# A change to a kernel

A Trainium2 kernel in raw Bass. Each change is traced through the code before it is run; then its result is given, and at the end why.

## The inputs

From the reference program:

~~~python
kernel_name = 'mk_flamingo_gated_d1_seqx_r4_00dab9'
~~~

The reference program's inputs, by name, type and shape:

~~~text
x: float32 [4, 512, 512]
ctx_512: float32 [4, 512, 128]
g_xattn: float32 [1]
g_ffn: float32 [1]
L0_xattn_Wq: float32 [512, 512]
L0_xattn_Wkv_expand: float32 [1024, 128]
L0_xattn_Wout: float32 [512, 512]
L0_ffn_w_gating: float32 [2, 512, 2048]
L0_ffn_w_linear: float32 [2048, 512]
~~~

## The kernel

This version passes the check below. Parts that the changes do not touch are left out, as marked.

~~~python
from contextlib import ExitStack
from itertools import count
import concourse.bass as bass
from concourse import mybir
F32 = mybir.dt.float32
F32R = mybir.dt.float32r
F16 = mybir.dt.float16
BF16 = mybir.dt.bfloat16
FP8 = mybir.dt.float8e4
U16 = mybir.dt.uint16
ALU = mybir.AluOpType
ACT = mybir.ActivationFunctionType
AX = mybir.AxisListType
P = 128
HEADS_IN_GROUP = 4
HD = P // HEADS_IN_GROUP
PARTS = 3 * HD
STACK = PARTS + 2
W_SCALE = -(2.0**-20)
A_SCALE = 2.0**-8
EPS = 1e-5
# ... lines 22 to 30 stand in the diff
    L = ctxT.shape[1]
    F = w_linear.shape[0]
    TT = S // P
    KD = D // P
    GROUPS = D // P
    FT = F // P
    SCALE = float(HD) ** -0.5
    assert L == P and S == 512 and D == 512 and TT == 4 and GROUPS == 4
    MAX_UNITS = [(q, h, 2) for q in (0, 1) for h in (0, 2)] + [(q, h, 1) for q in (2, 3) for h in range(4)]
    NM = len(MAX_UNITS)
    FULL_RATE = 256
    def number(n, g):
        return GROUPS * n + g
    def stack_turn(n, g):
        return 2 * n + g // 2 + 1
# ... lines 46 to 63 stand in the diff
        return c % 3 == 2
    with ExitStack() as stack:
        def sb(name, shape, dt):
            return stack.enter_context(nc.sbuf_tensor(name, shape, dt))
        def sem(name):
            return stack.enter_context(nc.semaphore(name))
# ... lines 70 to 73 left out
        w_down = sb("w_down", [P, FT, D], BF16)
# ... lines 75 to 78 left out
        x_tile = [sb(f"x_tile{i}", [P, D], F32) for i in range(2)]
        hT_hi, hT_lo = (sb(f"hT_{s}", [P, KD, S], F32R) for s in ("hi", "lo"))
        ctx_raw = sb("ctx_raw", [P, S], F32)
        ctx_hi, ctx_lo = (sb(f"ctx_{s}", [P, S], F32R) for s in ("hi", "lo"))
        k_part = [sb(f"k_part_{s}", [P, S], F32R) for s in ("hi", "lo")]
        q_stack = [sb(f"q_stack{i}", [P, HEADS_IN_GROUP, S], F32R) for i in range(2)]
        k_stack = [sb(f"k_stack{i}", [P, HEADS_IN_GROUP, S], F32R) for i in range(2)]
# ... lines 86 to 89 left out
        row_max = sb("row_max", [P, TT * HEADS_IN_GROUP], F32)
        neg_hi, neg_lo = (sb(f"neg_{s}", [TT * HEADS_IN_GROUP, P], F32R) for s in ("hi", "lo"))
        att = sb("att", [P, S], F32)
        attT_hi, attT_lo = (sb(f"attT_{s}", [P, GROUPS, S], F32R) for s in ("hi", "lo"))
        h2T = att[:, :].bitcast(FP8).rearrange("p (k t) -> p k t", k=KD)
        aT = big[:, :].bitcast(F16).rearrange("p (j t) -> p j t", j=FT)
        q_part = [sb(f"q_part_{s}", [P, S], F32R) for s in ("hi", "lo")]
        gelu, y_bf = ([half[:, 256 * i:256 * i + 256].bitcast(BF16) for i in range(2)] for half in q_part)
        w_raw = [x_res[:, i, :] for i in range(TT)]
        w_raw += [w_down[:, 8 + 2 * i:10 + 2 * i, :].rearrange("p j f -> p (j f)").bitcast(F32) for i in range(4)]
# ... lines 100 to 105 stand in the diff
        ones = sb("ones", [P, HD], F32)
        gate_raw = sb("gate_raw", [P, 2], F32)
        gate = sb("gate", [P, 2], F32)
# ... lines 109 to 113 left out
        psum = [stack.enter_context(nc.psum_tensor(f"scoresT{i}", [P, 2, 512], F32)) for i in range(2)]
        work = [stack.enter_context(nc.psum_tensor(f"work{i}", [P, 512], F32)) for i in range(2)]
# ... lines 116 to 118 left out
        consts_ready = sem("consts_ready")
        const_step = sem("const_step")
        ones_ready = sem("ones_ready")
        gates_in = sem("gates_in")
        gates_ready = sem("gates_ready")
# ... lines 124 to 130 stand in the diff
        conv_step_dve = sem("conv_step_dve")
        conv_step_pool = sem("conv_step_pool")
        conv_dve = sem("conv_dve")
        conv_pool = sem("conv_pool")
        x_in = [sem(f"x_in{i}") for i in range(2)]
        x_res_in = sem("x_res_in")
        ctx_in = sem("ctx_in")
        ctx_hi_ready, ctx_lo_ready = sem("ctx_hi_ready"), sem("ctx_lo_ready")
        ln1_moments, ln1_rstd, h1_ready = sem("ln1_moments"), sem("ln1_rstd"), sem("h1_ready")
        h1T_ps, hT_hi_ready, hT_lo_ready = sem("h1T_ps"), sem("hT_hi_ready"), sem("hT_lo_ready")
        k_ps, k_hi_ready, k_lo_ready = sem("k_ps"), sem("k_hi_ready"), sem("k_lo_ready")
        q_ps, q_hi_ready, q_lo_ready = sem("q_ps"), sem("q_hi_ready"), sem("q_lo_ready")
        k_stacked = [sem(f"k_stacked{i}") for i in range(2)]
        q_stacked = [sem(f"q_stacked{i}") for i in range(2)]
        rows_stacked = [sem(f"rows_stacked{i}") for i in range(2)]
        v_ps, v_ready = sem("v_ps"), sem("v_ready")
        max_ps, max_ready, maxT_ps, neg_ready = sem("max_ps"), sem("max_ready"), sem("maxT_ps"), sem("neg_ready")
        scores_ps, exp_ready, tri_ready = sem("scores_ps"), sem("exp_ready"), sem("tri_ready")
        pv_done, inverse_ready, att_ready = sem("pv_done"), sem("inverse_ready"), sem("att_ready")
        attT_hi_ready, attT_lo_ready = sem("attT_hi_ready"), sem("attT_lo_ready")
        proj_ps, x2_ready = sem("proj_ps"), sem("x2_ready")
        ln2_moments, ln2_rstd, h2_ready = sem("ln2_moments"), sem("ln2_rstd"), sem("h2_ready")
        h2T_ps, h2T_ready = sem("h2T_ps"), sem("h2T_ready")
        gate_ps, ff1_ps, gelu_ready, act_ready = sem("gate_ps"), sem("ff1_ps"), sem("gelu_ready"), sem("act_ready")
        y_ps, y_ready, out_ready, out_stored = sem("y_ps"), sem("y_ready"), sem("out_ready"), sem("out_stored")
        block = stack.enter_context(nc.Block())
        held_values = count()
        def wait_apart(queue, semaphore, value):
            if not isinstance(value, int):
                with queue.register(f"{semaphore.name}_{next(held_values)}") as held:
                    queue.reg_mov(held, value)
                    queue.wait_ge(consts_ready, 3)
                    queue.wait_ge(semaphore, held)
                return
            queue.wait_ge(consts_ready, 3)
            queue.wait_ge(semaphore, value)
        def round_chunk(engine, queue, c, step, done):
            kind, a, k, m = chunks[c]
            dst = w_up[:, k, a, 512 * m:512 * m + 512] if kind == "gating" else w_down[:, a, :]
            before = converted_by_dve(c) if is_dve_chunk(c) else c + 1 - converted_by_dve(c)
            raw = w_raw[ring_place(c)]
# ... lines 172 to 183 stand in the diff
                   else w_linear[P * a:P * a + P, :])
            engine.dma_start(w_raw[ring_place(c)], src).then_inc(chunk_in[ring_place(c)], 16)
        @block.sync
        def _(sp):
            def load_x_tile(n, tt):
                sp.dma_start(x_tile[tt % 2][:, :],
                             x[bass.ds(n, 1), P * tt:P * tt + P, :].rearrange("a p d -> (a p) d")
                             ).then_inc(x_in[tt % 2], 16)
            def load_ctx(n):
                sp.dma_start(ctx_raw[:, :], ctxT[bass.ds(n, 1), :, :].rearrange("a p s -> (a p) s")
                             ).then_inc(ctx_in, 16)
            def load_x_res(n):
                sp.dma_start(x_res[:, :, :], x[bass.ds(n, 1), :, :].rearrange("a (t p) d -> (a p) t d", p=P)
                             ).then_inc(x_res_in, 16)
            def to_stack(dst, part, src, done):
                sp.dma_start(dst[HD * part:HD * part + HD, :, :].bitcast(F32), src[:, :].bitcast(F32)
                             ).then_inc(done, 16)
            def stack_keys(n, g):
                dst, done = k_stack[g % 2], k_stacked[g % 2]
                sp.wait_ge(k_hi_ready, number(n, g) + 1)
                to_stack(dst, 0, k_part[0], done)
                to_stack(dst, 1, k_part[0], done)
                sp.wait_ge(k_lo_ready, number(n, g) + 1)
                to_stack(dst, 2, k_part[1], done)
            def stack_queries(n, g):
                dst, done = q_stack[g % 2], q_stacked[g % 2]
                sp.wait_ge(q_hi_ready, number(n, g) + 1)
                to_stack(dst, 0, q_part[0], done)
                to_stack(dst, 2, q_part[0], done)
                sp.wait_ge(q_lo_ready, number(n, g) + 1)
                to_stack(dst, 1, q_part[1], done)
            def stack_rows(n, g):
                for i, part in enumerate((neg_hi, neg_lo)):
                    sp.wait_ge(neg_ready, 2 * number(n, g) + 1 + i)
                    sp.dma_start(q_stack[g % 2][PARTS + i:PARTS + i + 1, :, :].bitcast(F32), part[:, :].bitcast(F32)
# ... lines 219 to 222 left out
            sp.dma_start(wkv_raw, wkvT[:, :]).then_inc(wkv_in, 16)
            sp.dma_start(wq_raw.rearrange("p (k o) -> p k o", k=KD), wqT.rearrange("(k p) o -> p k o", p=P)
                         ).then_inc(wq_in, 16)
            for i, g_in in enumerate((g_xattn, g_ffn)):
                sp.dma_start(gate_raw[:, i:i + 1], g_in.rearrange("(o a) -> o a", o=1).broadcast_to([P, 1])
                             ).then_inc(gates_in, 16)
            for tt in (2, 3):
                sp.wait_ge(h1T_ps, tt - 1)
                load_x_tile(0, tt)
            for c in range(RING - 2):
                if c == RING // 2:
                    sp.wait_ge(w_lo_ready, 1)
                load_chunk(sp, c)
            sp.dma_start(wo_raw.rearrange("p (k o) -> p k o", k=KD), woT.rearrange("(k p) o -> p k o", p=P)
# ... lines 237 to 242 left out
            def batch(n, last):
                first = isinstance(n, int) and n == 0
                if not first:
                    wait_apart(sp, out_stored, 64 * n)
                    load_x_res(n)
                if not last:
                    sp.wait_ge(h2T_ps, TT * n)
                    load_x_tile(n + 1, 0)
                    load_x_tile(n + 1, 1)
                    sp.wait_ge(ctx_lo_ready, n + 1)
                    load_ctx(n + 1)
                for g in range(GROUPS):
                    if g == 1 and not last:
                        for tt in (2, 3):
                            sp.wait_ge(h1T_ps, TT * (n + 1) + tt - 1)
                            load_x_tile(n + 1, tt)
                    if g < 2 or not last:
                        wait_apart(sp, scores_ps, 8 * number(n, g + 1))
                        stack_keys(n, g + 2)
                        stack_queries(n, g + 2)
# ... lines 263 to 271 stand in the diff
                                 x_res[:, tt, :]).then_inc(out_stored, 16)
            batch(0, False)
            with sp.Fori(1, B - 1) as n:
                batch(n, False)
            batch(B - 1, True)
            sp.wait_ge(out_stored, 64 * B)
        @block.tensor
        def _(pe):
            def three_products(dst, pairs, first=True, final=True):
                terms = [(a, b) for s_hi, s_lo, m_hi, m_lo in pairs for a, b in
                         ((s_hi, m_hi), (s_hi, m_lo), (s_lo, m_hi))]
                for i, (a, b) in enumerate(terms):
                    last = nc.tensor.matmul(dst, a, b, start=(first and i == 0),
                                            stop=(final and i == len(terms) - 1))
                return last
            def transpose_h1(n, tt):
                pe.wait_ge(h1_ready, TT * n + tt + 1)
                for k in range(KD):
                    last = nc.tensor.transpose(work[tt % 2][:, P * k:P * k + P], x_tile[tt % 2][:, P * k:P * k + P],
                                               ident[:, :])
                last.then_inc(h1T_ps, 1)
            def project_keys(n, g):
                if g % GROUPS == 0:
                    pe.wait_ge(ctx_hi_ready, n + g // GROUPS + 1)
                    pe.wait_ge(ctx_lo_ready, n + g // GROUPS + 1)
                f = slice(P * (g % GROUPS), P * (g % GROUPS) + P)
                three_products(work[0][:, :], [(wkv_hi[:, f], wkv_lo[:, f], ctx_hi[:, :], ctx_lo[:, :])]
                               ).then_inc(k_ps, 1)
            def project_queries(n, g):
                if g % GROUPS == 0:
                    pe.wait_ge(hT_hi_ready, TT * (n + g // GROUPS + 1))
                    pe.wait_ge(hT_lo_ready, TT * (n + g // GROUPS + 1))
                f = slice(P * (g % GROUPS), P * (g % GROUPS) + P)
                three_products(work[1][:, :], [(wq_hi[:, k, f], wq_lo[:, k, f], hT_hi[:, k, :], hT_lo[:, k, :])
                                               for k in range(KD)]).then_inc(q_ps, 1)
            def project_values(n, tt):
                t = slice(P * tt, P * tt + P)
                three_products(work[tt % 2][:, :],
                               [(ctx_hi[:, t], ctx_lo[:, t], wkv_hi[:, D:2 * D], wkv_lo[:, D:2 * D])]
                               ).then_inc(v_ps, 1)
            def max_unit(n, g, u):
                if u == 0:
                    pe.wait_ge(k_stacked[g % 2], 48 * stack_turn(n, g))
                    pe.wait_ge(q_stacked[g % 2], 48 * stack_turn(n, g))
                if u >= 2:
                    pe.wait_ge(max_ready, NM * number(n, g) + u - 1)
# ... lines 318 to 320 left out
                for i in range(count):
                    dst = work[u % 2][:, width * i:width * i + width]
                    nc.tensor.matmul(dst, q_stack[g % 2][0:PARTS, h0 + i, P * tt:P * tt + P],
                                     k_stack[g % 2][0:PARTS, h0 + i, 0:width], start=True, stop=False)
                    last = nc.tensor.matmul(dst[:, keys - P:keys], ident_bf[:, :], mask_bf[:, :],
                                            start=False, stop=True)
# ... lines 327 to 333 stand in the diff
                if kt == 0 and pair == 0:
                    pe.wait_ge(rows_stacked[g % 2], 32 * stack_turn(n, g))
                if kt == 0 and g == 0:
                    pe.wait_ge(act_ready, 2 * FT * n)
                else:
                    pe.wait_ge(exp_ready, unit - 1)
                for i in range(2):
                    h = 2 * pair + i
                    width = max(S - P * kt, FULL_RATE)
                    last = nc.tensor.matmul(psum[pair][:, i, S - width:S],
# ... lines 344 to 346 left out
            def values_unit(n, g, kt):
                pe.wait_ge(tri_ready, TT * number(n, g) + kt + 1)
                if kt == 0 and g == 0:
                    pe.wait_ge(v_ready, TT * (n + 1))
                    pe.wait_ge(h2T_ready, TT * n)
                elif kt == 0:
                    pe.wait_ge(att_ready, number(n, g))
                for dst, is_sum in ((ps_att, False), (ps_sum, True)):
                    for h in range(HEADS_IN_GROUP):
                        r = slice(HD * h, HD * h + HD)
                        c = HD * (HEADS_IN_GROUP * g + h)
                        last = nc.tensor.matmul(dst[r, P * kt:S], ones[:, :] if is_sum else values[:, kt, c:c + HD],
# ... lines 359 to 361 left out
            def project_out(n, tt, groups):
# ... lines 363 to 365 left out
                last = three_products(work[tt % 2][:, :],
                                      [(attT_hi[:, g, t], attT_lo[:, g, t], wo_hi[:, g, :], wo_lo[:, g, :])
                                       for g in groups], groups[0] == 0, groups[-1] == GROUPS - 1)
                if groups[-1] == GROUPS - 1:
                    last.then_inc(proj_ps, 1)
            def transpose_h2(n, tt):
# ... lines 372 to 374 left out
                else:
                    pe.wait_ge(h2T_ready, TT * n + tt - 1)
                for k in range(KD):
                    last = nc.tensor.transpose(ps_h2T[tt % 2][:, P * k:P * k + P],
# ... lines 379 to 389 stand in the diff
                        last = nc.tensor.matmul(psum[i][:, j % 2, :], w_up[:, k, i, P * j:P * j + P], h2T[:, k, :],
                                                start=(k == 0), stop=(k == KD - 1))
                    last.then_inc(ready, 1)
            def down(n, tt):
# ... lines 394 to 399 stand in the diff
            def slot(n, g, order):
                for what in order:
                    kind, arg = what[0], what[1:]
                    if kind == "S":
                        scores_unit(n, g, int(arg[0]), int(arg[1]))
                    elif kind == "V":
                        values_unit(n, g, int(arg))
                    elif kind == "M":
                        u = int(arg)
                        if u == 0 and g == 1 and "H0" in order:
                            pe.wait_ge(hT_lo_ready, TT * (n + 1) + 1)
                        elif u == 1 and g == 1 and "H0" in order:
                            pe.wait_ge(hT_lo_ready, TT * (n + 1) + 2)
                        elif u == 0 and "K" in order:
# ... lines 414 to 421 stand in the diff
                    elif kind == "H":
                        tt = int(arg)
                        if tt == 0:
# ... lines 425 to 452 stand in the diff
            for tt in range(TT):
                if tt >= 2:
                    pe.wait_ge(hT_lo_ready, tt - 1)
# ... lines 456 to 464 left out
            for tt in range(TT):
                if tt == 0:
                    pe.wait_ge(k_lo_ready, 1)
                elif tt == 1:
                    pe.wait_ge(q_lo_ready, 1)
# ... lines 470 to 472 left out
            for u in range(NM):
                if u < 2:
                    pe.wait_ge(v_ready, 3 + u)
# ... lines 476 to 482 stand in the diff
            def batch(n, last):
                slot(n, 0, SLOT)
                slot(n, 1, SLOT if last else SLOT_1)
                slot(n, 2, [s for s in SLOT if s not in ("K", "Q")] if last else SLOT_2)
                slot(n, 3, [s for s in SLOT_3 if s[0] in "SV"] if last else SLOT_3)
# ... lines 488 to 495 stand in the diff
                for tt in (2, 3):
                    pe.wait_ge(x2_ready, TT * n + tt - 1)
                    project_out(n, tt, range(GROUPS))
                    transpose_h2(n, tt - 2)
                if not last:
# ... lines 501 to 511 stand in the diff
                    if tt >= 2:
                        pe.wait_ge(y_ready, TT * n + tt - 1)
                    elif not last:
# ... lines 515 to 521 left out
        def _(act):
            def copy(dst, src, done):
                nc.scalar.activation(dst, src, ACT.Copy).then_inc(done, 1)
            def split_ctx(n):
                act.wait_ge(ctx_in, 16 * (n + 1))
                copy(ctx_hi[:, :], ctx_raw[:, :], ctx_hi_ready)
            def hT_tile(n, tt):
                act.wait_ge(h1T_ps, TT * n + tt + 1)
                copy(hT_hi[:, :, P * tt:P * tt + P], work[tt % 2][:, :].rearrange("p (k t) -> p k t", k=KD),
                     hT_hi_ready)
            def keys_hi(n, g):
                act.wait_ge(k_ps, number(n, g) + 1)
                if g >= 1:
                    act.wait_ge(k_stacked[(g - 1) % 2], 48 * stack_turn(n, g - 1))
                copy(k_part[0][:, :], work[0][:, :], k_hi_ready)
            def queries_hi(n, g):
                act.wait_ge(q_ps, number(n, g) + 1)
                if g >= 1:
                    act.wait_ge(q_stacked[(g - 1) % 2], 48 * stack_turn(n, g - 1))
                if g == 2:
                    act.wait_ge(out_ready, TT * n)
                copy(q_part[0][:, :], work[1][:, :], q_hi_ready)
            def values_tile(n, tt):
                act.wait_ge(v_ps, TT * n + tt + 1)
                copy(values[:, tt, :], work[tt % 2][:, :], v_ready)
            def exp_unit(n, g, kt, pair):
# ... lines 548 to 551 left out
                nc.scalar.activation(probs[kt % 2][:, 2 * pair:2 * pair + 2, 0:q], psum[pair][:, :, P * kt:S],
                                     ACT.Exp, scale=SCALE).then_inc(exp_ready, 1)
# ... lines 554 to 556 left out
            def h2T_tile(n, tt):
                wait_apart(act, h2T_ps, TT * n + tt + 1)
                nc.scalar.activation(h2T[:, :, P * tt:P * tt + P], ps_h2T[tt % 2][:, :].rearrange("p (k t) -> p k t", k=KD),
                                     ACT.Copy, saturate=False).then_inc(h2T_ready, 1)
            def scale_chunk(group, u):
                if (group, u) not in chunk_after_unit:
                    return
                c = chunk_after_unit[group, u]
# ... lines 565 to 582 stand in the diff
                    hT_tile(n + 1, 3)
                first = isinstance(n, int) and n == 0
                if first:
                    scale_chunk(g + 1, -2)
                if g < 2 or not last:
                    keys_hi(n, g + 2)
                if first:
                    scale_chunk(g + 1, -1)
                if g < 2 or (g == 3 and not last):
                    queries_hi(n, g + 2)
                for kt in range(TT):
                    for pair in range(2):
                        exp_unit(n, g, kt, pair)
                        if first and kt >= 1:
                            for u in UNITS_AFTER[kt, pair]:
                                scale_chunk(g + 1, u)
# ... lines 599 to 617 left out
            scale_chunk(0, -2)
            keys_hi(0, 0)
            scale_chunk(0, -1)
# ... lines 621 to 623 left out
            for u in range(NM):
                scale_chunk(0, u)
# ... lines 626 to 629 left out
            def batch(n, last):
                for g in range(GROUPS):
# ... lines 632 to 636 left out
                attT_part(n, GROUPS - 1)
# ... lines 638 to 644 left out
                for j in range(FT):
                    if j == 0 and not last:
                        wait_apart(act, q_stacked[1], 48 * stack_turn(n, 5))
                    act.wait_ge(gate_ps, FT * n + j + 1)
                    if j >= 2:
# ... lines 650 to 655 stand in the diff
                    if tt >= 2:
                        act.wait_ge(out_ready, TT * n + tt - 1)
                    nc.scalar.activation(y_bf[tt % 2], work[tt % 2][:, :], ACT.Copy,
                                         scale=1.0 / (W_SCALE * A_SCALE)).then_inc(y_ready, 1)
# ... lines 660 to 664 left out
        def _(dve):
            def subtract(dst, a, b, done):
                nc.vector.tensor_tensor(dst, a, b, ALU.subtract).then_inc(done, 1)
            def statistics(src, i, made, before):
                nc.vector.bn_stats(stats[:, i, :], src).then_inc(made, 1)
                wait_apart(dve, made, 2 * before + 1)
                nc.vector.bn_aggr(moments[:, i, :], stats[:, i, :]).then_inc(made, 1)
            def normal(src, dst, i, rstd_made, done, before):
                dve.wait_ge(rstd_made, 2 * before + 2)
                nc.vector.tensor_scalar(dst, src, moments[:, i, 0:1], rstd[:, i:i + 1], ALU.subtract, ALU.mult
                                        ).then_inc(done, 1)
            def statistics_1(n, tt):
                dve.wait_ge(x_in[tt % 2], 16 * (2 * n + tt // 2 + 1))
                statistics(x_tile[tt % 2][:, :], tt % 2, ln1_moments, TT * n + tt)
            def normal_1(n, tt):
                normal(x_tile[tt % 2][:, :], x_tile[tt % 2][:, :], tt % 2, ln1_rstd, h1_ready, TT * n + tt)
            def hT_low(n, tt):
                dve.wait_ge(hT_hi_ready, TT * n + tt + 1)
                t = slice(P * tt, P * tt + P)
                subtract(hT_lo[:, :, t], work[tt % 2][:, :].rearrange("p (k t) -> p k t", k=KD),
                         hT_hi[:, :, t].bitcast(F32), hT_lo_ready)
            def keys_low(n, g):
                dve.wait_ge(k_hi_ready, number(n, g) + 1)
                subtract(k_part[1][:, :], work[0][:, :], k_part[0][:, :].bitcast(F32), k_lo_ready)
            def queries_low(n, g):
                dve.wait_ge(q_hi_ready, number(n, g) + 1)
                subtract(q_part[1][:, :], work[1][:, :], q_part[0][:, :].bitcast(F32), q_lo_ready)
            def max_unit(n, g, u):
# ... lines 693 to 695 left out
                if u == 0 and not (isinstance(n, int) and n == 0 and g == 0):
                    dve.wait_ge(maxT_ps, number(n, g))
                dve.wait_ge(max_ps, NM * number(n, g) + u + 1)
                nc.vector.reduce_max(row_max[:, :].rearrange("p (h t) -> p h t", t=TT)[:, h0:h0 + count, tt],
# ... lines 700 to 706 stand in the diff
                nc.vector.tensor_scalar(neg_hi[:, :], src, -1.0, None, ALU.mult).then_inc(neg_ready, 1)
                dve.wait_ge(neg_ready, 2 * number(n, g) + 1)
                nc.vector.scalar_tensor_tensor(out=neg_lo[:, :], in0=src, scalar=-1.0, in1=neg_hi[:, :].bitcast(F32),
                                               op0=ALU.mult, op1=ALU.subtract).then_inc(neg_ready, 1)
# ... lines 711 to 716 left out
            def add_attention(n, tt):
# ... lines 718 to 720 left out
                nc.vector.scalar_tensor_tensor(out=x_res[:, tt, :], in0=work[tt % 2][:, :], scalar=gate[:, 0:1],
                                               in1=x_res[:, tt, :], op0=ALU.mult, op1=ALU.add).then_inc(x2_ready, 1)
# ... lines 723 to 725 left out
            def normal_2(n, tt):
                if tt >= 2:
                    dve.wait_ge(h2T_ps, TT * n + tt - 1)
                normal(x_res[:, tt, :], x_tile[tt % 2][:, :], tt % 2, ln2_rstd, h2_ready, TT * n + tt)
            def activations(n, j):
                dve.wait_ge(ff1_ps, FT * n + j + 1)
                dve.wait_ge(gelu_ready, FT * n + j + 1)
                nc.vector.scalar_tensor_tensor(out=aT[:, j, :], in0=psum[1][:, j % 2, :], scalar=A_SCALE / W_SCALE,
                                               in1=gelu[j % 2], op0=ALU.mult, op1=ALU.mult).then_inc(act_ready, 1)
                dve.wait_ge(act_ready, 2 * (FT * n + j) + 1)
                bits = aT[:, j, :].bitcast(U16)
                nc.vector.tensor_scalar(bits, bits, BITS_MAGIC, BITS_MAGIC, ALU.add, ALU.subtract
                                        ).then_inc(act_ready, 1)
            def prepare_chunk(group, u):
# ... lines 740 to 746 stand in the diff
                if before >= 0 and is_dve_chunk(before):
# ... lines 748 to 760 stand in the diff
            for tt in (0, 1):
                statistics_1(0, tt)
            for tt in (0, 1):
                normal_1(0, tt)
            dve.wait_ge(w_hi_ready, 1)
            subtract(wkv_lo[:, :], wkv_raw, wkv_hi[:, :].bitcast(F32), w_lo_ready)
            hT_low(0, 0)
            hT_low(0, 1)
# ... lines 769 to 773 left out
            subtract(wq_lo[:, :, :].rearrange("p k o -> p (k o)"), wq_raw,
                     wq_hi[:, :, :].rearrange("p k o -> p (k o)").bitcast(F32), w_lo_ready)
            hT_low(0, 2)
            hT_low(0, 3)
            prepare_chunk(0, -2)
            keys_low(0, 0)
            prepare_chunk(0, -1)
            queries_low(0, 0)
            for u in range(NM):
                max_unit(0, 0, u)
                prepare_chunk(0, u)
            negated_max(0, 0)
            dve.wait_ge(w_hi_ready, 3)
            subtract(wo_lo[:, :, :].rearrange("p k o -> p (k o)"), wo_raw,
                     wo_hi[:, :, :].rearrange("p k o -> p (k o)").bitcast(F32), w_lo_ready)
            keys_low(0, 1)
# ... lines 790 to 798 stand in the diff
                if g < 2 or not last:
                    keys_low(n, g + 2)
                if first:
                    prepare_chunk(g + 1, -1)
                if g < 2 or not last:
                    queries_low(n, g + 2)
                if g == 1 and not last:
                    hT_low(n + 1, 0)
                    hT_low(n + 1, 1)
                for u in range(NM):
                    if g < 3 or not last:
                        max_unit(n, g + 1, u)
                    if first:
                        prepare_chunk(g + 1, u)
                    for i, u_stats, u_normal in ((0, 2, 5), (1, 6, 9)):
                        if u == u_stats and prepare:
                            statistics_1(n + 1, 2 * g + i)
                        elif u == u_normal and prepare:
# ... lines 817 to 822 stand in the diff
                    slot(n, g, last)
                for first in (0, 2):
                    for tt in (first, first + 1):
                        add_attention(n, tt)
                        statistics_2(n, tt)
                    for tt in (first, first + 1):
# ... lines 829 to 834 stand in the diff
                                                   in1=x_res[:, tt, :], op0=ALU.mult, op1=ALU.add
                                                   ).then_inc(out_ready, 1)
            dve.wait_ge(gates_ready, 1)
# ... lines 838 to 842 left out
        def _(pool):
            def ctx_low(n):
                pool.wait_ge(ctx_hi_ready, n + 1)
                nc.gpsimd.tensor_tensor(ctx_lo[:, :], ctx_raw[:, :], ctx_hi[:, :].bitcast(F32), ALU.subtract
                                        ).then_inc(ctx_lo_ready, 1)
            def inverse_deviation(moments_made, rstd_made, n, tt):
                one = rstd[:, tt % 2:tt % 2 + 1]
                wait_apart(pool, moments_made, 2 * (TT * n + tt) + 2)
                nc.gpsimd.tensor_scalar(one, moments[:, tt % 2, 1:2], EPS, None, ALU.add).then_inc(rstd_made, 1)
                pool.wait_ge(rstd_made, 2 * (TT * n + tt) + 1)
                nc.gpsimd.tensor_tensor(one, one, minus_half[:, :], ALU.pow).then_inc(rstd_made, 1)
            def attT_low(n, g):
                pool.wait_ge(attT_hi_ready, number(n, g) + 1)
                nc.gpsimd.tensor_tensor(attT_lo[:, g, :], att[:, :], attT_hi[:, g, :].bitcast(F32), ALU.subtract
                                        ).then_inc(attT_lo_ready, 1)
            nc.gpsimd.memset(ident[:, :], 0.0).then_inc(const_step, 1)
# ... lines 859 to 862 left out
            nc.gpsimd.affine_select(out=ident[:, :], in_=ident[:, :], compare_op=ALU.not_equal, fill=1.0, base=0,
# ... lines 864 to 867 left out
            nc.gpsimd.tensor_copy(ident_bf[:, :], ident[:, :]).then_inc(consts_ready, 1)
# ... lines 869 to 873 left out
            def convert_chunks(group, units):
                for u in units:
                    if (group, u) in chunk_after_unit and not is_dve_chunk(chunk_after_unit[group, u]):
                        round_chunk(nc.gpsimd, pool, chunk_after_unit[group, u], conv_step_pool, conv_pool)
            convert_chunks(0, range(-2, NM))
            def batch(n, last):
                first = isinstance(n, int) and n == 0
                for g in range(GROUPS):
                    if first:
                        convert_chunks(g + 1, (-2, -1))
                    for kt in range(TT):
                        wait_apart(pool, exp_ready, 8 * number(n, g) + 2 * kt + 2)
                        tile = probs[kt % 2][:, :, 0:P]
                        nc.gpsimd.affine_select(out=tile, in_=tile, compare_op=ALU.is_ge, fill=0.0, base=0,
                                                pattern=[[0, HEADS_IN_GROUP], [1, P]], channel_multiplier=-1
# ... lines 889 to 891 left out
                        if first:
                            convert_chunks(g + 1, ((0, 1), (2, 3, 4), (5, 6, 7), range(8, NM))[kt])
                        if g == 1 and kt == 1 and not last:
                            ctx_low(n + 1)
                        if g < 2 and kt in (1, 2) and not last:
                            inverse_deviation(ln1_moments, ln1_rstd, n + 1, 2 * g + kt - 1)
# ... lines 898 to 903 stand in the diff
            batch(B - 1, True)
def kernel(x, ctx_512, g_xattn, g_ffn, L0_xattn_Wq, L0_xattn_Wkv_expand, L0_xattn_Wout, L0_ffn_w_gating,
           L0_ffn_w_linear):
# ... lines 907 to 910 left out
    def interleave(w):
        rows, cols = w.shape
        w = w.reshape(rows, cols // P, HEADS_IN_GROUP, HD)
        return w.transpose(0, 1, 3, 2).reshape(rows, cols)
    wkvT = _np.asarray(L0_xattn_Wkv_expand).T
    host = {
# ... lines 917 to 920 left out
        "wqT": interleave(_np.asarray(L0_xattn_Wq).T),
        "wkvT": _np.concatenate([interleave(wkvT[:, :wkvT.shape[1] // 2]), wkvT[:, wkvT.shape[1] // 2:]], axis=1),
        "woT": _np.asarray(L0_xattn_Wout).T,
# ... lines 924 to 937 left out
~~~

## The check

Each version is built for the chip and then run in the instruction-level simulator with its race detector on. The run must end, and the outputs must be finite and agree with the reference within bounds. A version can fail by a data race, a semaphore race, a deadlock, NaN or inf, wrong values, a read of memory that it has not written, or a refusal by the build. The simulator fills memory that was never written with NaN and refuses most reads of bytes that still belong to an earlier tile. The race detector takes semaphore waits and drains, with what follows from them, as order. Queue order serves between TensorE's matmuls and transposes, except in the row-tile case below; on another engine it does not order a compute instruction's write after an earlier compute instruction's read, whatever the distance. It also counts as data races, when nothing orders them, two engines on one PSUM bank and 32-partition quadrant, reads included; two matmuls from different row tiles of one tiling mode into one bank and quadrant; and two Pool instructions in which different Q7 cores both read or both write the same 16 partitions, the cores being counted from each operand's start partition. A wait on an engine's compute instruction covers its earlier compute instructions. Most reads of SBUF or PSUM bytes last written under another tensor's name are refused, padding included.

## Change 1, to the kernel above

~~~diff
--- before.py
+++ after.py
@@ -22,9 +22,9 @@
 MASKED = -1.0e30
 LEAST_MAGIC = 1.5 * 2.0**-6
 BITS_MAGIC = 1.5 * 2.0**30
-SLOT = "K Q S00 S01 S10 M0 S11 M1 V0 M2 S20 M3 S21 M4 V1 M5 S30 M6 S31 M7 V2 M8 M9 M10 M11 T V3".split()
-SLOT_1 = "K Q S00 S01 H0 H1 S10 M0 S11 M1 V0 M2 S20 M3 S21 M4 V1 M5 S30 M6 S31 M7 V2 M8 M9 M10 M11 T V3".split()
-SLOT_2 = "H2 H3 K S00 S01 Q S10 M0 S11 M1 V0 M2 S20 M3 S21 M4 V1 M5 S30 M6 S31 M7 V2 M8 M9 M10 M11 T V3".split()
+SLOT = "K Q S00 S01 M0 S10 M1 S11 V0 M2 M3 S20 M4 S21 M5 V1 M6 S30 M7 S31 M8 V2 M9 M10 M11 V3 T".split()
+SLOT_1 = "K Q S00 S01 H0 H1 S10 M0 S11 M1 V0 M2 M3 S20 M4 S21 M5 V1 M6 S30 M7 S31 M8 V2 M9 M10 M11 V3 T".split()
+SLOT_2 = "H2 H3 K S00 S01 Q S10 M0 S11 M1 V0 M2 M3 S20 M4 S21 M5 V1 M6 S30 M7 S31 M8 V2 M9 M10 M11 V3 T".split()
 SLOT_3 = SLOT + ["W0", "W1"]
 def flamingo_layer(nc, x, ctxT, g_xattn, g_ffn, wqT, wkvT, woT, w_gating, w_linear, out):
     B, S, D = x.shape
@@ -46,18 +46,20 @@
     chunks = [("gating", i, k, m) for k in (1, 2, 3, 0) for i in range(2) for m in range(F // 512)]
     chunks += [("linear", j, 0, 0) for j in range(FT)]
     NC = len(chunks)
+    FFN = GROUPS + 1
     places = [(0, u) for u in (-2, -1, 1, 3, 5, 7, 9, 11)]
-    places += [(g + 1, u) for g in range(GROUPS) for u in (-2, -1, *range(2, NM - 2))]
+    places += [(g + 1, u) for g in range(GROUPS) for u in (-2, -1, 2, 4, 6, 7, 9)]
+    LATE = len(places)
+    places += [(FFN, j) for j in range(12)]
     chunk_after_unit = {place: c for c, place in enumerate(places)}
     assert len(chunk_after_unit) == NC
-    RING = 8
-    FIRST_SHORT = NC - RING // 2
+    RING, LATE_RING = 8, 3
     def chunk_before(c):
-        return c - RING // 2 if c >= FIRST_SHORT else c - RING
+        return (c - LATE_RING if c - LATE_RING >= LATE else -1) if c >= LATE else c - RING
     def ring_place(c):
-        return c % (RING // 2) if c >= FIRST_SHORT else c % RING
+        return RING + c % LATE_RING if c >= LATE else c % RING
     def loads_of_chunk(c):
-        return c // RING + (2 if c >= FIRST_SHORT else 1)
+        return (c - LATE) // LATE_RING + 1 if c >= LATE else c // RING + 1
     def converted_by_dve(c):
         return (c + 1) // 3
     def is_dve_chunk(c):
@@ -100,6 +102,10 @@
         w_magic = [big[:, 3584 + 256 * i:3584 + 256 * i + 256].bitcast(BF16) for i in range(2)]
         w_magic.append(sb("w_magic", [P, 512], BF16)[:, :])
         MAGICS = len(w_magic)
+        w_raw += [x_tile[0][:, :], x_tile[1][:, :], ctx_raw[:, :]]
+        w_magic_late = [k_part[i // 2][:, 256 * (i % 2):256 * (i % 2) + 256].bitcast(BF16) for i in range(MAGICS)]
+        def magic_of_chunk(c):
+            return (w_magic_late if c >= LATE else w_magic)[c % MAGICS]
         ident = sb("ident", [P, P], F32)
         ident_bf = sb("ident_bf", [P, P], BF16)
         mask_bf = sb("mask_bf", [P, P], BF16)
@@ -124,7 +130,7 @@
         wq_in, wkv_in, wo_in = sem("wq_in"), sem("wkv_in"), sem("wo_in")
         w_hi_ready = sem("w_hi_ready")
         w_lo_ready = sem("w_lo_ready")
-        chunk_in = [sem(f"chunk_in{i}") for i in range(RING)]
+        chunk_in = [sem(f"chunk_in{i}") for i in range(RING + LATE_RING)]
         magic_step = sem("magic_step")
         magic_ready = sem("magic_ready")
         scaled_ready = sem("scaled_ready")
@@ -172,12 +178,12 @@
             if kind == "gating" and k == 0:
                 queue.wait_ge(w_lo_ready, 3)
             if kind == "linear" and a >= FT // 2:
-                queue.wait_ge(conv_dve, converted_by_dve(NC - RING - 1))
-                queue.wait_ge(conv_pool, NC - RING - converted_by_dve(NC - RING - 1))
+                queue.wait_ge(conv_dve, converted_by_dve(LATE - 1))
+                queue.wait_ge(conv_pool, LATE - converted_by_dve(LATE - 1))
             queue.wait_ge(scaled_ready, c + 1)
-            engine.tensor_tensor(raw, w_magic[c % MAGICS], raw, ALU.add).then_inc(step, 1)
+            engine.tensor_tensor(raw, magic_of_chunk(c), raw, ALU.add).then_inc(step, 1)
             queue.wait_ge(step, before)
-            engine.tensor_tensor(dst, w_magic[c % MAGICS], raw, ALU.subtract).then_inc(done, 1)
+            engine.tensor_tensor(dst, magic_of_chunk(c), raw, ALU.subtract).then_inc(done, 1)
         def load_chunk(engine, c):
             kind, a, k, m = chunks[c]
             src = (w_gating[a, P * k:P * k + P, 512 * m:512 * m + 512] if kind == "gating"
@@ -263,9 +269,18 @@
                     if g < 3 or not last:
                         stack_rows(n, g + 1)
                 if first:
-                    sp.wait_ge(conv_dve, converted_by_dve(NC - 1))
-                    sp.wait_ge(conv_pool, NC - converted_by_dve(NC - 1))
+                    sp.wait_ge(conv_dve, converted_by_dve(LATE - 1))
+                    sp.wait_ge(conv_pool, LATE - converted_by_dve(LATE - 1))
                     load_x_res(n)
+                    sp.wait_ge(h2T_ps, TT)
+                    sp.wait_ge(ctx_lo_ready, 2)
+                    for c in range(LATE, NC):
+                        before = chunk_before(c)
+                        if before >= 0 and is_dve_chunk(before):
+                            sp.wait_ge(conv_dve, converted_by_dve(before))
+                        elif before >= 0:
+                            sp.wait_ge(conv_pool, before + 1 - converted_by_dve(before))
+                        load_chunk(sp, c)
                 for tt in range(TT):
                     sp.wait_ge(out_ready, TT * n + tt + 1)
                     sp.dma_start(out[bass.ds(n, 1), P * tt:P * tt + P, :].rearrange("a p d -> (a p) d"),
@@ -327,7 +342,8 @@
                 last.then_inc(max_ps, 1)
             def transpose_max(n, g):
                 pe.wait_ge(max_ready, NM * number(n, g) + NM)
-                nc.tensor.transpose(work[1][0:TT * HEADS_IN_GROUP, 0:P], row_max[:, :], ident[:, :]
+                pe.wait_ge(exp_ready, 8 * number(n, g))
+                nc.tensor.transpose(psum[1][0:TT * HEADS_IN_GROUP, 0, 0:P], row_max[:, :], ident[:, :]
                                     ).then_inc(maxT_ps, 1)
             def scores_unit(n, g, kt, pair):
                 unit = 8 * number(n, g) + 2 * kt + pair
@@ -379,11 +395,10 @@
                                                x_tile[tt % 2][:, P * k:P * k + P], ident[:, :])
                 last.then_inc(h2T_ps, 1)
             def up(n, j):
-                if j == 0:
-                    pe.wait_ge(h2T_ready, TT * (n + 1))
                 for i, ready in ((0, gate_ps), (1, ff1_ps)):
                     if j < 2:
                         wait_apart(pe, exp_ready, 8 * number(n, 4))
+                        pe.wait_ge(h2T_ready, TT * (n + 1))
                     else:
                         wait_apart(pe, act_ready, 2 * (FT * n + j - 2) + 1)
                     for k in range(KD):
@@ -394,6 +409,10 @@
                 for j in range(FT):
                     if tt == 0:
                         pe.wait_ge(act_ready, 2 * (FT * n + j) + 2)
+                        if isinstance(n, int) and n == 0:
+                            c = NC - FT + j
+                            pe.wait_ge(conv_dve, converted_by_dve(c))
+                            pe.wait_ge(conv_pool, c + 1 - converted_by_dve(c))
                     last = nc.tensor.matmul(work[tt % 2][:, :], aT[:, j, P * tt:P * tt + P], w_down[:, j, :],
                                             start=(j == 0), stop=(j == FT - 1))
                 last.then_inc(y_ps, 1)
@@ -414,8 +433,8 @@
                             pe.wait_ge(k_lo_ready, number(n, g + 3))
                         elif u == 1 and "K" in order:
                             pe.wait_ge(q_lo_ready, number(n, g + 3))
-                        elif u == 1:
-                            pe.wait_ge(neg_ready, 2 * number(n, g + 1))
+                        elif u < 2:
+                            pe.wait_ge(max_ready, NM * number(n, g + 1))
                         max_unit(n, g + 1, u)
                     elif kind == "T":
                         transpose_max(n, g + 1)
@@ -425,28 +444,30 @@
                             pe.wait_ge(k_lo_ready, number(n, 4))
                         elif tt == 1:
                             pe.wait_ge(q_lo_ready, number(n, 4))
-                        elif tt == 3:
-                            pe.wait_ge(neg_ready, 2 * number(n, g + 1))
+                        else:
+                            pe.wait_ge(max_ready, NM * number(n, g + 1))
                         transpose_h1(n + 1, tt)
                     elif kind == "K":
-                        if g == 0:
-                            pe.wait_ge(y_ready, TT * n)
-                            pe.wait_ge(k_lo_ready, number(n, 2))
+                        if g == 0 and isinstance(n, int) and n == 0:
+                            pe.wait_ge(k_lo_ready, 2)
+                        elif g == 0:
+                            pe.wait_ge(y_ready, TT * n - 1)
                         elif g == 2:
                             pe.wait_ge(hT_lo_ready, TT * (n + 1) + 3)
                         project_keys(n, g + 2)
                     elif kind == "Q":
-                        if g == 0:
-                            pe.wait_ge(q_lo_ready, number(n, 2))
+                        if g == 0 and isinstance(n, int) and n == 0:
+                            pe.wait_ge(q_lo_ready, 2)
+                        elif g == 0:
+                            pe.wait_ge(y_ready, TT * n)
                         elif g == 2:
                             pe.wait_ge(hT_lo_ready, TT * (n + 1) + 4)
                         else:
-                            pe.wait_ge(neg_ready, 2 * number(n, g + 1))
+                            pe.wait_ge(max_ready, NM * number(n, g + 1))
                         project_queries(n, g + 2)
                     elif kind == "W":
                         tt = int(arg)
-                        if tt == 1:
-                            pe.wait_ge(neg_ready, 2 * number(n, 5))
+                        pe.wait_ge(max_ready, NM * number(n, 5))
                         project_values(n + 1, tt)
             pe.wait_ge(consts_ready, 3)
             pe.wait_ge(ones_ready, 2)
@@ -476,7 +497,6 @@
                 max_unit(0, 0, u)
             transpose_max(0, 0)
             project_keys(0, 1)
-            pe.wait_ge(neg_ready, 2)
             project_queries(0, 1)
             pe.wait_ge(w_hi_ready, 3)
             pe.wait_ge(w_lo_ready, 3)
@@ -488,8 +508,6 @@
                 for tt in range(2):
                     if not last:
                         pe.wait_ge(v_ready, TT * (n + 1) + 1 + tt)
-                    elif tt == 1:
-                        pe.wait_ge(neg_ready, 2 * number(n, 4))
                     project_out(n, tt, range(GROUPS - 1))
                 for tt in range(2):
                     project_out(n, tt, [GROUPS - 1])
@@ -501,11 +519,12 @@
                     for tt in (2, 3):
                         pe.wait_ge(x2_ready, TT * n + tt + 1)
                         project_values(n + 1, tt)
+                pe.wait_ge(neg_ready, 2 * number(n, 4 if last else 5))
                 transpose_h2(n, 2)
                 transpose_h2(n, 3)
                 if isinstance(n, int) and n == 0:
-                    pe.wait_ge(conv_dve, converted_by_dve(NC - 1))
-                    pe.wait_ge(conv_pool, NC - converted_by_dve(NC - 1))
+                    pe.wait_ge(conv_dve, converted_by_dve(LATE - 1))
+                    pe.wait_ge(conv_pool, LATE - converted_by_dve(LATE - 1))
                 for j in range(FT):
                     up(n, j)
                 for tt in range(TT):
@@ -565,18 +584,16 @@
                 act.wait_ge(magic_ready, c + 1)
                 raw = w_raw[ring_place(c)]
                 nc.scalar.activation(raw, raw, ACT.Copy, scale=-W_SCALE).then_inc(scaled_ready, 1)
-                coming = c + 2 if c + 2 >= FIRST_SHORT else c + RING - 2
-                if c + 2 >= FIRST_SHORT or coming < FIRST_SHORT:
-                    if coming < NC:
-                        before = chunk_before(coming)
-                        if before >= 0:
-                            if is_dve_chunk(before):
-                                act.wait_ge(conv_dve, converted_by_dve(before))
-                            else:
-                                act.wait_ge(conv_pool, before + 1 - converted_by_dve(before))
-                        load_chunk(nc.scalar, coming)
-            UNITS_AFTER = {(1, 0): (0,), (1, 1): (1, 2), (2, 0): (3,), (2, 1): (4, 5), (3, 0): (6,),
-                           (3, 1): range(7, NM)}
+                coming = c + RING - 2
+                if coming < LATE:
+                    before = chunk_before(coming)
+                    if before >= 0 and is_dve_chunk(before):
+                        act.wait_ge(conv_dve, converted_by_dve(before))
+                    elif before >= 0:
+                        act.wait_ge(conv_pool, before + 1 - converted_by_dve(before))
+                    load_chunk(nc.scalar, coming)
+            UNITS_AFTER = {(1, 0): (0,), (1, 1): (1, 2, 3), (2, 0): (4,), (2, 1): (5, 6), (3, 0): (7,),
+                           (3, 1): range(8, NM)}
             def slot(n, g, last):
                 if g == 2 and not last:
                     hT_tile(n + 1, 2)
@@ -650,6 +667,8 @@
                         act.wait_ge(act_ready, 2 * (FT * n + j - 2) + 1)
                     nc.scalar.activation(gelu[j % 2], psum[0][:, j % 2, :], ACT.Gelu_apprx_tanh,
                                          scale=1.0 / W_SCALE).then_inc(gelu_ready, 1)
+                    if isinstance(n, int) and n == 0:
+                        scale_chunk(FFN, j)
                 nc.scalar.activation(table_loader[:, 1:2], gate[:, 0:1], ACT.Exp)
                 for tt in range(TT):
                     act.wait_ge(y_ps, TT * n + tt + 1)
@@ -700,7 +719,7 @@
                                      work[u % 2][:, 0:count * width].rearrange("p (h k) -> p h k", h=count)[:, :, 0:keys],
                                      AX.X).then_inc(max_ready, 1)
             def negated_max(n, g):
-                src = work[1][0:TT * HEADS_IN_GROUP, 0:P]
+                src = psum[1][0:TT * HEADS_IN_GROUP, 0, 0:P]
                 dve.wait_ge(maxT_ps, number(n, g) + 1)
                 if not (isinstance(n, int) and n == 0 and g == 0):
                     dve.wait_ge(rows_stacked[(g - 1) % 2], 32 * stack_turn(n, g - 1))
@@ -740,7 +759,7 @@
                 if (group, u) not in chunk_after_unit:
                     return
                 c = chunk_after_unit[group, u]
-                magic = w_magic[c % MAGICS]
+                magic = magic_of_chunk(c)
                 raw = w_raw[ring_place(c)]
                 dve.wait_ge(chunk_in[ring_place(c)], 16 * loads_of_chunk(c))
                 before = c - MAGICS
@@ -748,13 +767,15 @@
                     dve.wait_ge(conv_dve, converted_by_dve(before))
                 elif before >= 0:
                     dve.wait_ge(conv_pool, before + 1 - converted_by_dve(before))
+                if c == LATE:
+                    dve.wait_ge(k_stacked[1], 48 * stack_turn(0, 5))
                 nc.vector.tensor_scalar(magic.bitcast(U16), raw.bitcast(U16)[:, 1::2],
                                         0x7F80, 0x40, ALU.bitwise_and, ALU.bitwise_or).then_inc(magic_step, 1)
                 dve.wait_ge(magic_step, c + 1)
                 nc.vector.tensor_scalar(magic, magic, LEAST_MAGIC, None, ALU.max).then_inc(magic_ready, 1)
-                if c >= 1 and is_dve_chunk(c - 1):
+                if c >= 1 and c != LATE and is_dve_chunk(c - 1):
                     round_chunk(nc.vector, dve, c - 1, conv_step_dve, conv_dve)
-                if c == NC - 1 and is_dve_chunk(c):
+                if c in (LATE - 1, NC - 1) and is_dve_chunk(c):
                     round_chunk(nc.vector, dve, c, conv_step_dve, conv_dve)
             for i in range(2):
                 nc.vector.memset(k_stack[i][PARTS:PARTS + 2, :, :].bitcast(F32), 1.0).then_inc(ones_ready, 1)
@@ -790,9 +811,6 @@
             queries_low(0, 1)
             def slot(n, g, last):
                 prepare = g < 2 and not last
-                if g == 2 and not last:
-                    hT_low(n + 1, 2)
-                    hT_low(n + 1, 3)
                 first = isinstance(n, int) and n == 0
                 if first:
                     prepare_chunk(g + 1, -2)
@@ -817,6 +835,9 @@
                             normal_1(n + 1, 2 * g + i)
                 if g < 3 or not last:
                     negated_max(n, g + 1)
+                if g == 1 and not last:
+                    hT_low(n + 1, 2)
+                    hT_low(n + 1, 3)
                 divide(n, g)
             def batch(n, last):
                 for g in range(GROUPS):
@@ -829,6 +850,8 @@
                         normal_2(n, tt)
                 for j in range(FT):
                     activations(n, j)
+                    if isinstance(n, int) and n == 0:
+                        prepare_chunk(FFN, j)
                 for tt in range(TT):
                     dve.wait_ge(y_ready, TT * n + tt + 1)
                     nc.vector.scalar_tensor_tensor(out=x_res[:, tt, :], in0=y_bf[tt % 2], scalar=gate[:, 1:2],
@@ -898,6 +921,8 @@
                 attT_low(n, GROUPS - 1)
                 for tt in range(TT):
                     inverse_deviation(ln2_moments, ln2_rstd, n, tt)
+                if first:
+                    convert_chunks(FFN, range(FT))
             batch(0, False)
             with pool.Fori(1, B - 1) as n:
                 batch(n, False)
~~~

### Trace

1. Hunks, in order.
- SLOT lists: M units shift against S and V, and T moves behind V3.
- Chunk tables: FFN=5, LATE, LATE_RING=3, new `ring_place` and `loads_of_chunk`.
- Buffers: raw places 8..10 are x_tile[0], x_tile[1], ctx_raw; late magics lie in k_part.
- `chunk_in` grows to 11 semaphores. `round_chunk` uses `magic_of_chunk` and LATE bounds.
- SP loads the late chunks after x_res.
- PE: `transpose_max` writes psum[1] bank 0; `up`, `down` and the K/Q/H/M/W waits change; a `neg_ready` wait comes before `transpose_h2(n, 2)`.
- ACT: prefetch, UNITS_AFTER, late scaling. DVE: `negated_max` source, late preparing, `hT_low` tiles 2 and 3 moved. Pool: late conversion.

2. Counts. w_raw uses w_down rows 8..15, so FT=16 and F=2048. Chunks are 4·2·4=32 gating plus 16 linear, NC=48. NM=4+8=12. Places are 8+4·7=36=LATE, plus 12, giving 48; the assertion holds. Late chunks 36..47 are linear rows 4..15; rows 0..3 are chunks 32..35. Chunk 36 goes to place 8, load 1; 39 to place 8, load 2; 47 to place 10, load 4.

3. Early ring. SP loads 0..5; ACT at c loads c+6 while that is below 36, waiting for conversion of c-2, the former holder of c+6-8. Chunk 35 is loaded at c=29, place 3, load 5, and `35//8+1`=5. Consistent.

4. Does the new slot order deadlock in batch 0? Chunks sit at units -2, -1, 2, 4, 6, 7, 9.
- ACT scales u=2 after exp(1,1); S11 precedes M2, and V0 needs only Pool's first triangle.
- u=4 comes after exp(2,0); S20 precedes M4.
- u=6 comes after exp(2,1); M6 follows V1, whose triangle comes before Pool's conversion of (2,3,4).
- u=7 comes after exp(3,0); S30 precedes M7.
- u=9 comes after exp(3,1); M9 follows V2, whose triangle precedes conversion of (5,6,7).
- DVE's `normal_1` at u=9 needs Pool's kt=2, which needs u=7 scaled; DVE prepared that before.
- Chunk 35 (35%3=2) is rounded by DVE at its own prepare, waiting for `scaled_ready` 36; ACT scales it after exp(3,1) with nothing from a later DVE instruction.

No cycle among these.

5. Is psum[1] free for the transposed maxima? `pe.wait_ge(exp_ready, 8 * number(n, g))`: for T in slot 0 of batch 0 this is 8, all exps of that slot; in slot 3 it is 32. ACT is therefore off the bank. DVE reads it in both instructions of `negated_max`. The next writer is S00/S01; S00 waits `rows_stacked`, whose DMAs waited for neg_ready values 2·number+1 and +2, thus both reads. S01 writes psum[1] only after S00's wait. After slot 3 the writer is `up`, behind `neg_ready, 2 * number(n, 5)`: for n=0 that is 10, and `negated_max(0,4)` brings it to 10. In the last batch 2·number(n,4) matches `negated_max(n,3)`. The bank conflict does not arise.

6. Removed waits on work.
- K and Q without k_lo in slots 1 and 3: the previous T waited for `max_ready` NM, so both work banks have been read; Q repeats that wait.
- Slot 0, n≥1: work[0] was last read for y tile 2, count 4n-1, and work[1] for tile 3, count 4n; the waits are these numbers.
- n=0: k_lo and q_lo of 2 cover the prologue's projections.
- M0/M1 without K (last, slot 2) wait NM·number(n,3), all of the previous group.
- H2, H3 and W wait for finished maxima. `project_out` in the last batch follows slot 2's T.
- Prologue `project_queries(0,1)` follows `transpose_max(0,0)`, which waits 12.

All accounted for.

7. Late raw places. SP waits `h2T_ps` 4, so all four reads of x_tile are done, and `ctx_lo_ready` 2, so ctx_raw of batch 1 has been read by ACT and Pool. Reloads wait on the conversion of c-3. The next x_tile and ctx loads (batch 1) stand behind `out_stored` 64, which needs out_ready, y_ready, y_ps; `down` at tt=0 waited on conversions through c=47. Ordered through semaphores.

8. Late magics in k_part. At c=36 DVE waits `k_stacked[1]` 48·stack_turn(0,5)=48·3=144, the third key stacking on that semaphore (groups 1, 3, 5); SP's stacking DMAs have read both halves. 256 fp32 words make 512 bf16, three disjoint views under k_part's own name. Magic reuse waits for conversion of c-3. The next k_part write, `keys_hi(1,2)`, waits k_ps from a PE instruction after `down`. Old magics in `big` overlap aT rows 14 and 15; PE still waits for conversions through 35 before `up`.

9. Does the late pipeline close? ACT at j: gelu j, then scaling of 36+j, needing magic from DVE after activations j; activations j needs only gelu j and ff1. DVE rounds 38 at prepare 39, 41 at 42, 44 at 45, 47 at itself, all already scalable. Pool takes the others in order; `range(FT)` passes keys 12..15, which the dictionary test skips. Rows 8..15 wait for conversions through 35, and chunks 28..31 were the last held there. `down` asks for conv_dve 16 and conv_pool 32 at c=47, the actual totals. SP blocks in this loop only on conversions, which need no later SP work. It closes.

10. Moved `hT_low(n+1, 2)` and 3, now before `divide(n, 1)`. DVE waits hT_hi from ACT's start of slot 2, which waits for H2/H3 on PE. H2 needs `max_ready` and `h1_ready`, both produced by DVE in slot 1 before this point; V0 in slot 2, which waits att_ready, comes after H2/H3. Could ACT wait for att of group 1 before `hT_tile(n+1, 2)`? The placing of `attT_part` inside the ACT batch is in left-out lines; the printed slot begins with the hT tiles. This cannot be decided from the print.

11. hT overwrite: Q of slot 1, the last reader of hT for batch n, precedes H0 on PE; waiting on the transposes covers it, as the Trainium skill states that matmuls complete in program order.

12. Legality: Pool touches only SBUF in x_tile, ctx_raw and k_part. DVE's one PSUM input with an SBUF second stays within the PSUM page's one-PSUM-input rule. No new SBUF or PSUM allocation appears.

13. Weighing: no fault is established. The riskiest new accesses are psum[1] for the maxima, closed by the `exp_ready` wait and S00's `rows_stacked`, and x_tile as raw, closed by `down`'s conversion waits. The remaining doubt is a hang through the unseen ACT lines of step 10. Forecast: it passes.

Verdict before the run: it passes the check (chance of passing: 77 in 100).

### Result

The version passed the check.

## Why change 1 passed

A near version deadlocked:

~~~text
DeadlockException: Deadlock detected!
simulate(): machine quiescent with 8 timeline(s) still parked — deadlock:
  Core 0: DVE waits for SP, SP waits for DVE.
  The program has branches, so an instruction said to be still to come may never run.
  Core 0: DVE is stuck at I-5145 (EventSemaphore, just before kernel.py:741): x_res_in (Sem130) is 0 and must be >= 16. SP I-170 (DMACopy, kernel.py:202) would add 16, but comes 1 instruction after I-169, where SP is stuck; 2 more instructions would add to it.
[cut]
~~~

From that version to this one:

~~~diff
--- before.py
+++ after.py
@@ -396,9 +396,8 @@
                 last.then_inc(h2T_ps, 1)
             def up(n, j):
-                if j == 0:
-                    pe.wait_ge(h2T_ready, TT * (n + 1))
                 for i, ready in ((0, gate_ps), (1, ff1_ps)):
                     if j < 2:
                         wait_apart(pe, exp_ready, 8 * number(n, 4))
+                        pe.wait_ge(h2T_ready, TT * (n + 1))
                     else:
                         wait_apart(pe, act_ready, 2 * (FT * n + j - 2) + 1)
@@ -775,7 +774,7 @@
                 dve.wait_ge(magic_step, c + 1)
                 nc.vector.tensor_scalar(magic, magic, LEAST_MAGIC, None, ALU.max).then_inc(magic_ready, 1)
-                if c >= 1 and is_dve_chunk(c - 1):
+                if c >= 1 and c != LATE and is_dve_chunk(c - 1):
                     round_chunk(nc.vector, dve, c - 1, conv_step_dve, conv_dve)
-                if c == NC - 1 and is_dve_chunk(c):
+                if c in (LATE - 1, NC - 1) and is_dve_chunk(c):
                     round_chunk(nc.vector, dve, c, conv_step_dve, conv_dve)
             for i in range(2):
~~~

The place that could most easily have broken is the hand-over from the early ring to `x_res`. Ring places 0 to 3 are `x_res` itself, so SP waits `conv_dve` for `converted_by_dve(LATE - 1)` before `load_x_res(n)`. LATE is 36. Chunk 35 belongs to DVE (35 % 3 = 2), and the wait needs (35 + 1) // 3 = 12.

`if c in (LATE - 1, NC - 1) and is_dve_chunk(c):` makes DVE round chunk 35 in its own `prepare_chunk`, in slot 3. The twelfth increment then comes before the attention is added into `x_res`, and SP can go on. `c != LATE` stops a second rounding at chunk 36.

The near version tested only `c == NC - 1`. Chunk 35 was left to the preparation of chunk 36, which stands after `activations(n, j)` for j = 0 and so after all of `add_attention`. With 11 DVE conversions done, SP could not load `x_res`, and DVE could not pass the wait for it. The message shows this: DVE needs `x_res_in` at 16, it is 0, and the SP DMA that would add 16 comes one instruction after the one where SP is stuck. SP's own line is cut from the message, but its head says that SP waits for DVE, and the wait on DVE that stands just before `load_x_res(n)` is the `conv_dve` one. The deciding rule, that each engine runs its queue in order, shows in the code and the message.

On a chip. No chip run of this version is shown, and a pass in the simulator leaves that open.

The trace in hindsight. The forecast was right. Step 4 holds the deciding fact, that chunk 35 "is rounded by DVE at its own prepare", and closes it against ACT's scaling. It does not go on to SP's wait of 12 before `load_x_res`, nor to the DVE work that needs `x_res`, so the cycle most at risk was closed without being named. Step 9 considers SP only inside the late loop. Recounted numbers: none is wrong. One clause of step 4 is too narrow: "V0 needs only Pool's first triangle" leaves out that `values_unit` at kt = 0 also waits `v_ready` and `h2T_ready` in slot 0, and `att_ready` in later slots; in batch 0 these come from earlier work, so the conclusion stands. Step 10 rested on left-out ACT lines; the pass settles that no hang arose there in the simulator.

To carry over. When a software pipeline is cut in two and the last item of the first part is finished by the next item's step, check that this finish still comes, on the same queue, before the work that waits for the buffers it frees.
